# A change to a kernel

A Trainium2 kernel in raw Bass. Each change is traced through the code before it is run; then its result is given, and at the end why.

## The inputs

The reference program's inputs, by name, type and shape:

~~~text
x: float32 [4096, 128]
adj: float32 [4096, 4096]
L0_gnn_weight: float32 [128, 128]
L0_gnn_bias: float32 [128]
L1_gnn_W: float32 [128, 128]
L1_gnn_b: float32 [128]
L2_gnn_W_in: float32 [128, 128]
L2_gnn_W_out: float32 [128, 128]
L3_gnn_W1: float32 [128, 128]
L3_gnn_b1: float32 [128]
L3_gnn_W2: float32 [128, 128]
L3_gnn_b2: float32 [128]
~~~

## The kernel

This version passes the check below. Parts that the changes do not touch are left out, as marked.

~~~python
from contextlib import ExitStack
import numpy as np
import concourse.bass as bass
from concourse import mybir
from concourse.alu_op_type import AluOpType as ALU
F32 = mybir.dt.float32
F32R = mybir.dt.float32r
U32 = mybir.dt.uint32
ACT = mybir.ActivationFunctionType
AX_X = mybir.AxisListType.X
P = 128
N = 4096
NK = N // P
HALF = N // 2
HK = NK // 2
BANK = 512
# ... lines 17 to 23 stand in the diff
MIN_NORM = 1e-15
MAX_NORM = float(np.float32(1.0) - np.float32(0.004))
CLIP = float(np.float32(1.0 - 1e-7))
ARTANH_MAX_NORM = float(np.arctanh(MAX_NORM))
LN_EPS = 1e-5
DIST_EPS = 1e-10
SWEEPS = [("T", 0, 0, "ball"), ("T", 1, 0, "ball"),
          ("T", 0, 1, "swish"), ("T", 1, 1, "swish"),
          ("T", 0, 0, "swish_norm"), ("T", 1, 0, "swish_norm"),
          ("A", 0, 1, "columns"), ("A", 1, 1, "columns"),
          ("T", 0, 1, "rows"), ("T", 1, 1, "rows"),
          ("T", 0, 0, "embed"), ("T", 1, 0, "embed"),
          ("T", 0, 0, "last"), ("T", 1, 0, "last")]
NS = len(SWEEPS)
LAST = NS - 2
SUMMED = (0, 1, 6, 7)
# ... lines 40 to 46 stand in the diff
        "v": NORM_V + ["h_sum", "mx_sum", "mx_bias", "mb_sum", "floor", "h_clip"]
        + ["h_" + n for n in ARTANH_V]
        + ["hn_inv", "arg", "arg2", "cap", "mx_inv", "q", "q_sq", "x2", "xy", "xy1", "top", "left", "x2y2",
           "den", "den_floor", "den_inv", "top_q", "a", "c", "a_mx", "c_bias", "moved", "m_sum",
           "m_floor", "m_clip"] + ["m_" + n for n in ARTANH_V] + ["m_inv2", "m_scale", "out"],
        "a": ["std", "h", "hT", "h_sq", "mx_sq", "norms", "h_ln", "tanh", "m_sq", "m_norm", "m_ln"],
        "p": ["hT", "nat"]},
    "ball": {
        "v": ["s_sum", "s_floor", "s_inv", "s_scale", "u", "u_sum", "u_floor", "u_inv", "u_scale", "res"]
        + NORM_V,
        "a": ["yT", "s_sq", "s_norm", "u_sq", "u_norm", "u_tanh", "std", "out"], "p": ["nat"]},
    "swish": {"v": ["biased"], "a": ["yT", "out"], "p": ["nat"]},
# ... lines 59 to 65 stand in the diff
}
PSUM_READ = {"enter": ("v", "moved"), "ball": ("v", "u"), "swish": ("v", "biased"),
             "swish_norm": ("v", "biased"), "columns": ("v", "res"), "rows": ("v", "res"),
             "embed": ("v", "z"), "last": ("v", "out")}
OPERAND = {"enter": ("v", "out"), "ball": ("a", "out"), "swish": ("a", "out"),
           "swish_norm": ("a", "out"), "rows": ("a", "out")}
OPERAND_OF = {0: -2, 2: 0, 4: 2, 6: 4, 8: 4, 10: 8}
GV = ["neg", "eps", "sum", "total", "dlast", "scale", "operand", "places"]
# ... lines 74 to 77 left out
def step_counts():
    at = {}
    for who in "vap":
        n = 0
        for e, kind in enumerate(KINDS):
            at[who, e, "begin"] = n
            for name in STEPS[kind][who]:
# ... lines 85 to 88 left out
def graph_layers(nc, x, adj, adj_t, w_ball_t, b_ball, w_swish, b_swish, w_in, w_out, w_embed, b_embed,
                 w_last, b_last, eye, rows_dram, out):
    at = step_counts()
    first_ring, tile_at = [], {}
    n = 0
    for s, (mat, half, _, _) in enumerate(SWEEPS):
        kept = KEPT if mat == "T" else 0
        first_ring.append(n - kept)
        for t in range(kept, NK):
            tile_at[n] = NK * s + t
            n += 1
    with ExitStack() as ctx:
# ... lines 101 to 104 left out
        raw = sb("raw", [P, RAW, HALF])
# ... lines 106 to 108 left out
        operand = [sb("operand0", [P, NK, P]), sb("operand1", [P, NK, P])]
        res = sb("res", [P, NK, P])
        work = sb("work", [P, 2, HALF])
        yT, scr = work[:, 0, :], work[:, 1, :]
        split_x = sb("split_x", [P, 2, GROUP, 2, P], F32R)
        weights = {n: sb("weight_" + n, [P, P]) for n in ("ident", "ball", "swish", "in", "out", "embed", "last")}
        bias = {n: sb("bias_" + n, [P, P]) for n in ("ball", "swish", "embed", "last")}
        ball_bias = sb("ball_bias", [P, P])
        bb = sb("bb", [P, 8])
        stats = sb("stats", [P, HK, 6])
        SMALL = 40
        sm = sb("sm", [P, SMALL, HK])
        col_part = sb("col_part", [P, 2, NK])
        row_part = sb("row_part", [P, 2, NK])
        deg, pos, one, inv_sum = (sb(n, [P, NK]) for n in ("deg", "pos", "one", "inv_sum"))
        droot, dinv = sb("droot", [P, NK]), sb("dinv", [P, NK])
        z_sq = sb("z_sq", [P, NK])
        neg_sq = sb("neg_sq", [P, NK])
# ... lines 127 to 130 left out
        near_at = sb("near_at", [P, NK, TOPK], U32)
        near_w = sb("near_w", [P, NK, TOPK])
        gd = sb("gd", [P, 2, GROUP, TOPK])
        gs = sb("gs", [P, 2, 3, GROUP])
        dlast = sb("dlast", [P, NK])
# ... lines 136 to 140 left out
        near_rows = operand[1][:, 0:HK, :].rearrange("p (r t) f -> p r t f", t=TOPK)
        near_sum = operand[1][:, HK:NK, :]
        ps = ctx.enter_context(nc.psum_tensor("ps", [P, 8, BANK], F32))
        def by_tile(ap):
            return ap.rearrange("p (k f) -> p k f", f=P)
# ... lines 146 to 149 left out
        def nat(half):
            return by_tile(acc(half))
        def half_of(buf, half):
            return buf[:, half * HK:(half + 1) * HK]
        def per_node(v):
            return v.unsqueeze(2).broadcast_to([P, HK, P])
        def per_feature(v):
            return v[:, :].unsqueeze(1).broadcast_to([P, HK, P])
        raw_in = [sem(f"raw_in{i}") for i in range(RAW)]
# ... lines 159 to 180 left out
        def wait(eng, who, e, name):
            if at[who, e, name] > 0:
                eng.wait_ge(step[who], at[who, e, name])
        class Steps:
            def __init__(self, eng, who):
                self.eng, self.who, self.count = eng, who, 0
            def did(self, e, name, ins):
                assert at[self.who, e, name] == self.count + 1, (KINDS[e], name)
                self.count += 1
                ins.then_inc(step[self.who], 1)
            def own(self):
                self.eng.wait_ge(step[self.who], self.count)
        class Woven:
            def __init__(self, steps):
                self.steps, self.behind = steps, 0
                if steps is not None:
                    self.behind = next(steps, None)
            def after(self, t):
                while self.behind is not None and self.steps is not None and self.behind <= t:
                    self.behind = next(self.steps, None)
            def finish(self):
                self.after(NK)
        def apart(eng):
            eng.sem_inc(waited)
        def wait_operand(eng, s, half):
            if s >= LAST:
# ... lines 207 to 209 left out
            who, name = OPERAND[KINDS[e]]
            wait(eng, who, e, name)
        def hi_slot_free(eng, s, t, i=0):
            if NK * s + t >= HI:
                eng.wait_ge(tile_done, NK * s + t - HI + 1 + BODY * i)
        @block.sync
        def _(sp):
            sp.dma_start(res[:, 0:HK, :], x.rearrange("(k p) f -> p k f", p=P)[:, 0:HK, :]).then_inc(x_in[0], 16)
            for name, src in (("ident", eye), ("ball", w_ball_t), ("swish", w_swish), ("in", w_in),
                              ("out", w_out), ("embed", w_embed), ("last", w_last)):
                sp.dma_start(weights[name][:], src).then_inc(const_in, 16)
            for name, src in (("ball", b_ball), ("swish", b_swish), ("embed", b_embed), ("last", b_last)):
                sp.dma_start(bias[name][:], src.rearrange("(a f) -> a f", a=1).broadcast_to([P, P])
                             ).then_inc(const_in, 16)
            sp.dma_start(res[:, HK:NK, :], x.rearrange("(k p) f -> p k f", p=P)[:, HK:NK, :]).then_inc(x_in[1], 16)
# ... lines 225 to 229 left out
                    sp.wait_ge(rows_out[g % 2], 16 * (g // 2) + 16 * i)
                apart(sp)
                k = bass.ds(GROUP * g + 2 * GROUP * i, GROUP)
                sp.dma_start(rows_view[:, k, :], operand[0][:, k, :]).then_inc(rows_out[g % 2], 16)
            for s, (mat, half, _, _) in enumerate(SWEEPS):
                kept = KEPT if mat == "T" else 0
                src = {"T": adj_t, "A": adj}[mat]
# ... lines 237 to 243 stand in the diff
                                 ).then_inc(raw_in[r % RAW], 16)
                if s == LAST:
                    for t in range(kept, kept + RAW):
                        load(t)
                    store_rows(0)
                    store_rows(1)
# ... lines 250 to 266 stand in the diff
                sp.dma_start(out.rearrange("(k p) f -> p k f", p=P)[:, h * HK:(h + 1) * HK, :],
                             half_of(res, h)).then_inc(done_out, 16)
            sp.wait_ge(done_out, 32)
        @block.scalar
        def _(act):
            steps = Steps(act, "a")
            did = steps.did
            def v(i):
                return sm[:, i, :]
            def begin(e):
                for who in "vp":
# ... lines 278 to 339 stand in the diff
                    did(e, "u_tanh", nc.scalar.activation(v(16), v(15), ACT.Tanh))
                elif kind in ("swish", "swish_norm"):
                    yield 6
                    wait(act, "v", e, "biased")
                    if kind == "swish":
                        did(e, "out", nc.scalar.activation(half_of(operand[0], half), by_tile(scr), ACT.Silu))
                    else:
                        did(e, "swish", nc.scalar.activation(yT, scr, ACT.Silu))
                elif kind == "rows":
                    yield 6
                    wait(act, "v", e, "sum")
                    did(e, "droot", nc.scalar.activation(droot[:], deg[:], ACT.Sqrt))
                elif kind == "embed":
                    yield 7
# ... lines 354 to 362 stand in the diff
            nc.scalar.activation(bb[:, 1:2], bb[:, 0:1], ACT.Sqrt).then_inc(setup_a, 1)
            act.wait_ge(setup_v, 1)
            nc.scalar.activation(bb[:, 3:4], bb[:, 2:3], ACT.Tanh).then_inc(setup_a, 1)
            act.wait_ge(setup_v, 4)
            nc.scalar.activation(scr[:, 0:P], ball_bias[:], ACT.Square, accum_out=bb[:, 6:7]).then_inc(setup_a, 1)
            act.wait_ge(setup_a, 4)
            for _ in epilogue(0):
                pass
            for s, (mat, half, src, kind) in enumerate(SWEEPS):
                kept = KEPT if mat == "T" else 0
                sums = {"T": col_part, "A": row_part}[mat]
                if s == LAST:
                    for _ in epilogue(s + 1):
                        pass
                    for h in range(2):
                        sq_buf = work[:, h, :]
                        act.wait_ge(zp, ZP.index(f"zT{h}") + 1)
                        if h == 0:
                            wait(act, "v", s + 1, "end")
                            act.wait_ge(tile_done, NK * s)
# ... lines 383 to 387 left out
                    def weigh(g, i):
# ... lines 389 to 392 left out
                        nc.scalar.activation(near_w[:, k, :], gd[:, g % 2, :, :], ACT.Exp, scale=-0.5).then_inc(ga, 1)
# ... lines 394 to 396 left out
                    def leave(g, i=0):
                        for r in range(GROUP):
                            k = GROUP * g + r
                            for c in range(4):
# ... lines 401 to 404 left out
                                nc.scalar.activation(dist[k % 2][:, c * 2 * BANK:(c + 1) * 2 * BANK],
                                                     ps[:, 2 * c:2 * c + 2, :].rearrange("p b n -> p (b n)"),
                                                     ACT.Identity, bias=neg_sq[:, bass.ds(k + 2 * GROUP * i, 1)],
                                                     scale=2.0).then_inc(zz_out, 1)
# ... lines 409 to 421 left out
                def split_group(g, i=0):
                    if g in (0, NG // 2):
                        wait_operand(act, s, g // (NG // 2))
                    if NG * s + g >= 2:
                        act.wait_ge(tile_done, NK * s + GROUP * (g - 1) + BODY * i)
                    nc.scalar.copy(split_x[:, g % 2, :, 0, :], operand[src][:, bass.ds(GROUP * g + BODY * i, GROUP), :]
                                   ).then_inc(sx_hi, 1)
                def hi_part(t, i=0):
                    r = first_ring[s] + t
                    if t < kept:
                        act.wait_ge(kept_in[half][t], 16)
                        tile = kept_tiles[:, half, t, :]
                    else:
                        act.wait_ge(raw_in[r % RAW], 16 * (r // RAW + 1) + 16 * (BODY // RAW) * i)
                        tile = raw[:, r % RAW, :]
                    hi_slot_free(act, s, t, i)
                    if s in SUMMED:
                        nc.scalar.activation(hi[:, t % HI, :], tile, ACT.Identity,
                                             accum_out=sums[:, half, bass.ds(t + BODY * i, 1)]).then_inc(hi_ready, 1)
                    else:
                        nc.scalar.copy(hi[:, t % HI, :], tile).then_inc(hi_ready, 1)
# ... lines 443 to 449 stand in the diff
                    epi.after(t)
# ... lines 451 to 457 stand in the diff
            for _ in epilogue(NS + 1):
                pass
        @block.vector
        def _(dve):
            steps = Steps(dve, "v")
            def v(i):
                return sm[:, i, :]
            def did(e, name, ins):
                steps.did(e, name, ins)
                steps.own()
            def row_sum(dst, src):
                return nc.vector.tensor_reduce(dst, src, AX_X, ALU.add)
# ... lines 470 to 472 left out
            def norm_stats(e, half, behind):
                for k in range(HK):
                    ins = nc.vector.bn_stats(stats[:, k, :], res[:, half * HK + k, :])
                    if k == HK // 2 - 1:
                        yield behind
                did(e, "stats", ins)
                did(e, "diff", nc.vector.tensor_tensor(v(0), stats[:, :, 1], stats[:, :, 4], ALU.subtract))
                did(e, "msum", nc.vector.tensor_tensor(v(1), stats[:, :, 1], stats[:, :, 4], ALU.add))
                did(e, "vsum", nc.vector.tensor_tensor(v(2), stats[:, :, 2], stats[:, :, 5], ALU.add))
# ... lines 482 to 491 stand in the diff
                did(e, pre + "inv", nc.vector.reciprocal(v(17), v(16)))
                did(e, pre + "ratio", nc.vector.tensor_tensor(v(18), v(15), v(17), ALU.mult))
                did(e, pre + "sq", nc.vector.tensor_tensor(v(20), u, u, ALU.mult))
                did(e, pre + "p1", nc.vector.tensor_scalar(v(21), v(20), 1.0 / 7, 1.0 / 5, ALU.mult, ALU.add))
                did(e, pre + "p2", nc.vector.tensor_tensor(v(21), v(21), v(20), ALU.mult))
                did(e, pre + "p3", nc.vector.scalar_tensor_tensor(v(21), v(21), 1.0 / 3, v(20), ALU.add, ALU.mult))
                did(e, pre + "p4", nc.vector.scalar_tensor_tensor(v(21), v(21), 1.0, u, ALU.add, ALU.mult))
                did(e, pre + "small", nc.vector.tensor_scalar(v(22), u, 0.1, None, ALU.is_lt))
                wait(dve, "a", e, pre + "ln")
                did(e, pre + "gap", nc.vector.scalar_tensor_tensor(v(23), v(19), -0.5, v(21), ALU.mult, ALU.add))
                did(e, pre + "pick", nc.vector.tensor_tensor(v(23), v(23), v(22), ALU.mult))
                did(e, pre + "artanh", nc.vector.scalar_tensor_tensor(dst, v(19), 0.5, v(23), ALU.mult, ALU.add))
            def enter(e, half):
                yield 0
# ... lines 506 to 528 stand in the diff
                did(e, "q", nc.vector.tensor_tensor(v(28), v(27), v(28), ALU.mult))
                did(e, "q_sq", nc.vector.tensor_tensor(v(29), v(28), v(28), ALU.mult))
                did(e, "x2", nc.vector.tensor_tensor(v(29), v(29), v(10), ALU.mult))
                did(e, "xy", nc.vector.tensor_tensor(v(30), v(28), v(13), ALU.mult))
                did(e, "xy1", nc.vector.tensor_scalar(v(30), v(30), 2.0, 1.0, ALU.mult, ALU.add))
                did(e, "top", nc.vector.tensor_scalar(v(31), v(30), bb[:, 6:7], None, ALU.add))
                did(e, "left", nc.vector.tensor_scalar(v(32), v(29), -1.0, 1.0, ALU.mult, ALU.add))
                did(e, "x2y2", nc.vector.tensor_scalar(v(33), v(29), bb[:, 6:7], None, ALU.mult))
                did(e, "den", nc.vector.tensor_tensor(v(33), v(33), v(30), ALU.add))
                did(e, "den_floor", nc.vector.tensor_scalar(v(33), v(33), MIN_NORM, None, ALU.max))
                did(e, "den_inv", nc.vector.reciprocal(v(34), v(33)))
# ... lines 540 to 561 stand in the diff
                did(e, "pos", nc.vector.tensor_scalar(pos[:], total[:], 0.0, None, ALU.is_gt))
                did(e, "masked", nc.vector.tensor_tensor(inv_sum[:], total[:], pos[:], ALU.mult))
                did(e, "one", nc.vector.tensor_scalar(one[:], pos[:], -1.0, 1.0, ALU.mult, ALU.add))
                did(e, "safe", nc.vector.tensor_tensor(inv_sum[:], inv_sum[:], one[:], ALU.add))
                did(e, "inv", nc.vector.reciprocal(inv_sum[:], inv_sum[:]))
            def epilogue(e):
                kind, half = KINDS[e], e % 2
# ... lines 569 to 580 stand in the diff
                    did(e, "s_scale", nc.vector.scalar_tensor_tensor(v(12), v(11), ARTANH_MAX_NORM, v(12), ALU.min, ALU.mult))
# ... lines 582 to 609 stand in the diff
                    inverse_sums(e, row_part, deg)
# ... lines 611 to 623 stand in the diff
                                                                   ALU.mult, ALU.max))
                    yield 7
                    wait(dve, "a", e, "z_sq")
                    did(e, "z_sum", row_sum(half_of(z_sq, half), by_tile(yT)))
                elif kind == "last":
# ... lines 629 to 641 stand in the diff
            nc.vector.reciprocal(bb[:, 4:5], bb[:, 2:3]).then_inc(setup_v, 1)
            dve.wait_ge(setup_v, 2)
            dve.wait_ge(setup_a, 3)
            nc.vector.scalar_tensor_tensor(bb[:, 5:6], bb[:, 3:4], MAX_NORM, bb[:, 4:5], ALU.min, ALU.mult).then_inc(setup_v, 1)
            dve.wait_ge(setup_v, 3)
            nc.vector.tensor_scalar(ball_bias[:], bias["ball"][:], bb[:, 5:6], None, ALU.mult).then_inc(setup_v, 1)
            dve.wait_ge(setup_v, 4)
# ... lines 649 to 651 left out
            def sum_near(r, k, i=0):
                kk = k + GROUP * i
                dst = near_sum[:, bass.ds(kk - HK * (k >= HK), 1), :]
                for t in range(TOPK):
                    w = near_w[:, bass.ds(kk, 1), t]
                    if t == 0:
                        dve.wait_ge(fetched[r], 16 * TOPK * (k // GROUP + 1) + 16 * TOPK * i)
                        ins = nc.vector.tensor_scalar(dst, near_rows[:, r, t:t + 1, :], w, None, ALU.mult)
                    else:
                        dve.wait_ge(near_done, TOPK * k + t + TOPK * GROUP * i)
                        ins = nc.vector.scalar_tensor_tensor(dst, near_rows[:, r, t:t + 1, :], w, dst, ALU.mult, ALU.add)
                    ins.then_inc(near_done, 1)
            for s, (mat, half, src, kind) in enumerate(SWEEPS):
                kept = KEPT if mat == "T" else 0
                if s == LAST:
# ... lines 667 to 678 left out
                    def settle_a(g, i):
# ... lines 680 to 683 left out
                        nc.vector.tensor_scalar(gd[:, b, :, :], gd[:, b, :, :], DIST_EPS, None, ALU.add).then_inc(gv, 1)
                    def settle_b(g, i):
# ... lines 686 to 690 left out
                        nc.vector.tensor_tensor(gs[:, b, 0, :], gs[:, b, 0, :], deg[:, k], ALU.add).then_inc(gv, 1)
                    def settle_c(g, i):
# ... lines 693 to 696 left out
                        nc.vector.reciprocal(dlast[:, k], gs[:, b, 1, :]).then_inc(gv, 1)
                        dve.wait_ge(gv, base + 5)
                        nc.vector.tensor_tensor(gs[:, b, 2, :], dlast[:, k], droot[:, k], ALU.mult).then_inc(gv, 1)
                        dve.wait_ge(gv, base + 6)
                        for r in range(GROUP):
                            tile = operand[0][:, bass.ds(k0 + r, 1), :]
                            ins = nc.vector.tensor_scalar(tile, tile, gs[:, b, 2, r:r + 1], None, ALU.mult)
                        ins.then_inc(gv, 1)
# ... lines 705 to 729 left out
                def split_group(g, i=0):
                    dve.wait_ge(sx_hi, NG * s + g + 1 + (BODY // GROUP) * i)
                    nc.vector.tensor_tensor(split_x[:, g % 2, :, 1, :], operand[src][:, bass.ds(GROUP * g + BODY * i, GROUP), :],
                                            split_x[:, g % 2, :, 0, :].bitcast(F32), ALU.subtract).then_inc(sx_lo, 1)
                def lo_part(t, i=0):
                    tile = kept_tiles[:, half, t, :] if t < kept else raw[:, (first_ring[s] + t) % RAW, :]
                    dve.wait_ge(hi_ready, NK * s + t + 1 + BODY * i)
                    if NK * s + t >= LO:
                        dve.wait_ge(tile_done, NK * s + t - LO + 1 + BODY * i)
# ... lines 739 to 764 stand in the diff
                pass
        @block.gpsimd
        def _(pool):
            nc.gpsimd.memset(pick_half[:], -0.5).then_inc(setup_g, 1)
            nc.gpsimd.memset(two_rows[:].bitcast(F32), 0.0).then_inc(setup_g, 1)
            pool.wait_ge(setup_g, 2)
            nc.gpsimd.memset(two_rows[0:1, :].bitcast(F32), 1.0).then_inc(setup_g, 1)
            nc.gpsimd.memset(two_rows[32:33, :].bitcast(F32), 1.0).then_inc(setup_g, 1)
            def stage(g, i=0):
# ... lines 774 to 776 left out
                for part in range(2):
                    ins = nc.gpsimd.tensor_copy(split_x[:, g % 2, :, part, :], by_tile(zT[:, part, cols].bitcast(F32)))
                ins.then_inc(z_staged, 1)
            pool.wait_ge(zv, 2)
            pool.wait_ge(tile_done, NK * LAST)
# ... lines 782 to 789 left out
            for k in range(NK):
# ... lines 791 to 797 left out
        def _(pe):
            steps = Steps(pe, "p")
            def epilogue(e):
                kind, half = KINDS[e], e % 2
                bank_half = 1 if kind == "enter" else half
                if kind == "enter":
                    yield 3
                    wait(pe, "a", e, "h")
                    if e == 1:
                        wait(pe, "v", 0, "moved")
                    for k in range(HK):
                        ins = nc.tensor.transpose(nat(1)[:, k, :], by_tile(scr)[:, k, :], weights["ident"][:])
                    steps.did(e, "hT", ins)
# ... lines 811 to 823 stand in the diff
                                           start=True, stop=True, skip_group_check=True)
                steps.did(e, "nat", ins)
            pe.wait_ge(const_in, 16 * CONSTS)
            for _ in epilogue(0):
                pass
            for s, (mat, half, src, kind) in enumerate(SWEEPS):
                if s == LAST:
# ... lines 831 to 833 left out
                    for h in range(2):
                        wait(pe, "v", s + h, "leaky")
                        wait(pe, "v", s + h, "z")
                        for k in range(HK):
                            ins = nc.tensor.transpose(nat(h)[:, k, :], z[:, h * HK + k, :], weights["ident"][:])
                        ins.then_inc(zp, 1)
                    for h in range(2):
                        pe.wait_ge(za, ZA.index(f"sq{h}") + 1)
                        pe.wait_ge(zv, h + 1)
                        for b in range(4):
                            ins = nc.tensor.matmul(ps[:, 4 * h + b, :], pick_half[:], work[:, h, b * BANK:(b + 1) * BANK],
                                                   start=True, stop=True)
                        ins.then_inc(zp, 1)
                    pe.wait_ge(zv, len(ZV))
                    pe.wait_ge(za, len(ZA))
                    def distances(g, i=0):
                        pe.wait_ge(z_staged, g + 1 + 2 * i)
                        for r in range(GROUP):
                            k = GROUP * g + r
                            for c in range(4):
                                if k >= 1:
                                    pe.wait_ge(zz_out, 4 * (k - 1) + c + 1 + 8 * GROUP * i)
                                for b in (2 * c, 2 * c + 1):
# ... lines 857 to 861 left out
                                    ins = nc.tensor.matmul(ps[:, b, :], z_hi, zT[:, 0, cols], start=False, stop=True)
                                ins.then_inc(zz_done, 1)
# ... lines 864 to 870 left out
                elif s >= LAST:
                    pe.wait_ge(zz_out, 4 * NK)
                else:
                    who, name = PSUM_READ[KINDS[s]]
                    wait(pe, who, s, name)
                def products(t, i=0):
                    g = t // GROUP
                    if t % GROUP == 0:
                        pe.wait_ge(sx_lo, NG * s + g + 1 + (BODY // GROUP) * i)
                    pe.wait_ge(hi_ready, NK * s + t + 1 + BODY * i)
                    pe.wait_ge(lo_ready, NK * s + t + 1 + BODY * i)
                    x_hi, x_lo = split_x[:, g % 2, t % GROUP, 0, :], split_x[:, g % 2, t % GROUP, 1, :]
                    tile_hi, tile_lo = hi[:, t % HI, :], lo[:, t % LO, :]
                    for j, (w, tile) in enumerate(((x_hi, tile_lo), (x_hi, tile_hi), (x_lo, tile_hi))):
                        for b in range(4):
                            ins = nc.tensor.matmul(ps[:, 4 * half + b, :], w, tile[:, b * BANK:(b + 1) * BANK],
# ... lines 887 to 898 stand in the diff
def kernel(x, adj, L0_gnn_weight, L0_gnn_bias, L1_gnn_W, L1_gnn_b, L2_gnn_W_in, L2_gnn_W_out,
           L3_gnn_W1, L3_gnn_b1, L3_gnn_W2, L3_gnn_b2):
    import concourse.bacc as bacc
    from concourse.bass_utils import run_bass_kernel_spmd
    arrays = {
        "x": x, "adj": adj, "adj_t": np.asarray(adj).T, "w_ball_t": np.asarray(L0_gnn_weight).T,
# ... lines 905 to 909 left out
    args = [nc.dram_tensor(n, a.shape, F32, kind="ExternalInput").ap() for n, a in arrays.items()]
    rows_dram = nc.dram_tensor("rows", (N, P), F32, kind="Internal").ap()
    out = nc.dram_tensor("out", (N, P), F32, kind="ExternalOutput").ap()
# ... lines 913 to 915 left out
~~~

## The check

Each version is built for the chip and then run in the instruction-level simulator with its race detector on. The run must end, and the outputs must be finite and agree with the reference within bounds. A version can fail by a data race, a semaphore race, a deadlock, NaN or inf, wrong values, a read of memory that it has not written, or a refusal by the build. The simulator fills memory that was never written with NaN and refuses most reads of bytes that still belong to an earlier tile. The race detector takes semaphore waits and drains, with what follows from them, as order. Queue order serves between TensorE's matmuls and transposes, except in the row-tile case below; on another engine it does not order a compute instruction's write after an earlier compute instruction's read, whatever the distance. It also counts as data races, when nothing orders them, two engines on one PSUM bank and 32-partition quadrant, reads included; two matmuls from different row tiles of one tiling mode into one bank and quadrant; and two Pool instructions in which different Q7 cores both read or both write the same 16 partitions, the cores being counted from each operand's start partition. A wait on an engine's compute instruction covers its earlier compute instructions. Most reads of SBUF or PSUM bytes last written under another tensor's name are refused, padding included.

## Change 1, to the kernel above

~~~diff
--- before.py
+++ after.py
@@ -17,7 +17,8 @@
 GROUP = 4
 NG = NK // GROUP
 BODY = 8
-LOOPS = NK // BODY - 1
+PEELED = 16
+LOOPS = (NK - PEELED) // BODY
 RAW, HI, LO = 4, 4, 2
 KEPT = 2
 TOPK = 4
@@ -40,7 +41,7 @@
 KINDS = ["enter", "enter"] + [s[3] for s in SWEEPS]
 WEIGHT = {"enter": "ball", "ball": "ident", "swish": "swish", "swish_norm": "swish", "columns": "out",
           "rows": "in", "embed": "embed", "last": "last"}
-NORM_V = ["stats", "diff", "msum", "vsum", "dsq", "var", "vareps", "rstd", "shift"]
+NORM_V = ["stats", "diff", "msum", "vsum", "dsq", "var", "vareps", "rstd", "shift", "normed"]
 ARTANH_V = ["plus", "minus", "inv", "ratio", "sq", "p1", "p2", "p3", "p4", "small", "gap", "pick", "artanh"]
 STEPS = {
     "enter": {
@@ -59,7 +60,7 @@
     "swish_norm": {"v": ["biased", "res"] + NORM_V, "a": ["yT", "swish", "std", "out"], "p": ["nat"]},
     "columns": {"v": ["sum", "pos", "masked", "one", "safe", "inv", "res"], "a": ["yT"], "p": ["nat"]},
     "rows": {"v": ["sum", "pos", "masked", "one", "safe", "inv", "dinv", "res"] + NORM_V
-             + ["rstd_d", "shift_d"],
+             [:-1] + ["rstd_d", "shift_d", "normed"],
              "a": ["yT", "droot", "std", "out"], "p": ["nat"]},
     "embed": {"v": ["z", "leaky", "z_sum"], "a": ["yT", "z_sq"], "p": ["nat"]},
     "last": {"v": ["biased", "out"], "a": ["yT"], "p": ["near", "nat"]},
@@ -237,7 +238,7 @@
                 def load(t, i=0):
                     r = first_ring[s] + t
                     if r >= RAW:
-                        before = tile_at[r - RAW] if t < BODY else NK * s + t - RAW
+                        before = tile_at[r - RAW] if t < PEELED else NK * s + t - RAW
                         sp.wait_ge(lo_ready, before + 1 + BODY * i)
                     sp.dma_start(raw[:, r % RAW, :],
                                  src[bass.ds((t + BODY * i) * P, P), half * HALF:(half + 1) * HALF]
@@ -250,17 +251,17 @@
                     with sp.Fori(0, NG // 2 - 1) as i:
                         store_rows(2, i)
                         store_rows(3, i)
-                    for t in range(kept + RAW, BODY):
+                    for t in range(kept + RAW, PEELED):
                         load(t)
                 else:
-                    for t in range(BODY):
+                    for t in range(PEELED):
                         if t >= kept:
                             load(t)
                         elif s < 2:
                             sp.dma_start(kept_tiles[:, half, t, :], src[t * P:(t + 1) * P, half * HALF:(half + 1) * HALF]
                                          ).then_inc(kept_in[half][t], 16)
                 with sp.Fori(0, LOOPS) as i:
-                    for t in range(BODY, 2 * BODY):
+                    for t in range(PEELED, PEELED + BODY):
                         load(t, i)
             for h in range(2):
                 wait(sp, "v", NS + h, "out")
@@ -278,62 +279,62 @@
                     wait(act, who, e, "begin")
                 if e > 0:
                     steps.own()
-            def normalise(e, dst, half, name, behind):
+            def normalise(e, dst, name, behind):
                 wait(act, "v", e, "vareps")
                 did(e, "std", nc.scalar.activation(v(6), v(5), ACT.Sqrt))
                 yield behind
-                wait(act, "v", e, "shift_d" if KINDS[e] == "rows" else "shift")
-                for k in range(HK):
-                    ins = nc.scalar.activation(dst[:, k, :], res[:, half * HK + k, :], ACT.Relu,
-                                               bias=sm[:, 8, k:k + 1], scale=sm[:, 7, k:k + 1])
-                    if k == HK // 2 - 1:
-                        yield behind + 1
-                did(e, name, ins)
+                wait(act, "v", e, "normed")
+                did(e, name, nc.scalar.activation(dst, by_tile(scr), ACT.Relu))
             def epilogue(e):
                 kind, half = KINDS[e], e % 2
                 if kind == "enter":
                     yield 1
                     begin(e)
-                    yield from normalise(e, by_tile(scr), half, "h", 2)
-                    yield 5
+                    yield from normalise(e, by_tile(scr), "h", 3)
+                    yield 6
                     wait(act, "p", e, "hT")
                     did(e, "hT", nc.scalar.copy(yT, acc(1)))
                     steps.own()
                     did(e, "h_sq", nc.scalar.activation(scr, scr, ACT.Square))
-                    yield 6
+                    yield 8
                     wait(act, "v", e, "h_sum")
                     wait(act, "p", e, "nat")
                     did(e, "mx_sq", nc.scalar.activation(scr, acc(1), ACT.Square))
+                    yield 9
                     wait(act, "v", e, "mx_sum")
                     did(e, "norms", nc.scalar.activation(sm[:, 11:13, :], sm[:, 9:11, :], ACT.Sqrt))
-                    yield 7
+                    yield 10
                     wait(act, "v", e, "h_ratio")
                     did(e, "h_ln", nc.scalar.activation(v(19), v(18), ACT.Ln))
+                    yield 11
                     wait(act, "v", e, "arg2")
                     did(e, "tanh", nc.scalar.activation(v(27), v(26), ACT.Tanh))
+                    yield 14
                     wait(act, "v", e, "moved")
                     did(e, "m_sq", nc.scalar.activation(yT, scr, ACT.Square))
                     wait(act, "v", e, "m_sum")
                     did(e, "m_norm", nc.scalar.activation(v(11), v(9), ACT.Sqrt))
+                    yield 15
                     wait(act, "v", e, "m_ratio")
                     did(e, "m_ln", nc.scalar.activation(v(19), v(18), ACT.Ln))
                     return
-                if kind == "last":
-                    yield 7
+                yield 10 if kind == "last" else 2
                 begin(e)
                 act.wait_ge(tile_done, NK * (e - 1))
                 if kind == "last":
                     wait(act, "p", e, "near")
                 did(e, "yT", nc.scalar.copy(yT, acc(half)))
                 if kind == "ball":
-                    yield 6
+                    yield 5
                     wait(act, "p", e, "nat")
                     did(e, "s_sq", nc.scalar.activation(scr, acc(half), ACT.Square))
+                    yield 6
                     wait(act, "v", e, "s_sum")
                     did(e, "s_norm", nc.scalar.activation(v(10), v(9), ACT.Sqrt))
+                    yield 8
                     wait(act, "v", e, "u")
                     did(e, "u_sq", nc.scalar.activation(yT, scr, ACT.Square))
-                    yield 7
+                    yield 9
                     wait(act, "v", e, "u_sum")
                     did(e, "u_norm", nc.scalar.activation(v(14), v(13), ACT.Sqrt))
                     wait(act, "v", e, "u_floor")
@@ -354,9 +355,9 @@
                     wait(act, "v", e, "leaky")
                     did(e, "z_sq", nc.scalar.activation(by_tile(yT), half_of(z, half), ACT.Square))
                 if kind in ("ball", "swish_norm", "rows"):
-                    yield 7
+                    yield {"ball": 13, "swish_norm": 10, "rows": 11}[kind]
                     dst = operand[0 if kind == "rows" else 1]
-                    yield from normalise(e, half_of(dst, half), half, "out", 7)
+                    yield from normalise(e, half_of(dst, half), "out", {"ball": 15, "swish_norm": 12, "rows": 13}[kind])
             act.wait_ge(const_in, 16 * CONSTS)
             nc.scalar.activation(ball_bias[:], bias["ball"][:], ACT.Square, accum_out=bb[:, 0:1]).then_inc(setup_a, 1)
             act.wait_ge(setup_a, 1)
@@ -443,7 +444,7 @@
                 if s == LAST:
                     act.wait_ge(zz_done, 4 * NK)
                 epi = Woven(None if s == LAST else epilogue(s + 1))
-                for t in range(BODY):
+                for t in range(PEELED):
                     if t % GROUP == 0:
                         split_group(t // GROUP)
                     hi_part(t)
@@ -451,7 +452,7 @@
                 epi.finish()
                 wait_operand(act, s, 1)
                 with act.Fori(0, LOOPS) as i:
-                    for t in range(BODY, 2 * BODY):
+                    for t in range(PEELED, PEELED + BODY):
                         if t % GROUP == 0:
                             split_group(t // GROUP, i)
                         hi_part(t, i)
@@ -482,10 +483,17 @@
                 did(e, "dsq", nc.vector.tensor_tensor(v(3), v(0), v(0), ALU.mult))
                 did(e, "var", nc.vector.scalar_tensor_tensor(v(4), v(3), P / 4.0, v(2), ALU.mult, ALU.add))
                 did(e, "vareps", nc.vector.tensor_scalar(v(5), v(4), 1.0 / P, LN_EPS, ALU.mult, ALU.add))
-                yield behind + 1
+                yield behind + 2
                 wait(dve, "a", e, "std")
                 did(e, "rstd", nc.vector.reciprocal(v(7), v(6)))
                 did(e, "shift", nc.vector.scalar_tensor_tensor(v(8), v(1), -0.5, v(7), ALU.mult, ALU.mult))
+                if KINDS[e] == "rows":
+                    did(e, "rstd_d", nc.vector.tensor_tensor(v(7), v(7), half_of(dinv, half), ALU.mult))
+                    did(e, "shift_d", nc.vector.tensor_tensor(v(8), v(8), half_of(dinv, half), ALU.mult))
+                for k in range(HK):
+                    ins = nc.vector.tensor_scalar(by_tile(scr)[:, k, :], res[:, half * HK + k, :], sm[:, 7, k:k + 1],
+                                                  sm[:, 8, k:k + 1], ALU.mult, ALU.add)
+                did(e, "normed", ins)
             def artanh(e, pre, u, dst):
                 did(e, pre + "plus", nc.vector.tensor_scalar(v(15), u, 1.0, None, ALU.add))
                 did(e, pre + "minus", nc.vector.tensor_scalar(v(16), u, -1.0, 1.0, ALU.mult, ALU.add))
@@ -506,23 +514,25 @@
                 begin(e)
                 dve.wait_ge(x_in[half], 16)
                 yield from norm_stats(e, half, 1)
-                yield 5
+                yield 6
                 wait(dve, "a", e, "h_sq")
                 did(e, "h_sum", row_sum(v(9), by_tile(scr)))
-                yield 6
+                yield 8
                 wait(dve, "a", e, "mx_sq")
                 did(e, "mx_sum", row_sum(v(10), by_tile(scr)))
+                yield 9
                 did(e, "mx_bias", nc.vector.tensor_tensor(by_tile(scr), nat(1), per_feature(ball_bias), ALU.mult))
                 did(e, "mb_sum", row_sum(v(13), by_tile(scr)))
                 wait(dve, "a", e, "norms")
                 did(e, "floor", nc.vector.tensor_scalar(sm[:, 11:13, :], sm[:, 11:13, :], MIN_NORM, None, ALU.max))
                 did(e, "h_clip", nc.vector.tensor_scalar(v(14), v(11), CLIP, None, ALU.min))
-                yield 7
+                yield 10
                 artanh_h = v(24)
                 artanh(e, "h_", v(14), artanh_h)
                 did(e, "hn_inv", nc.vector.reciprocal(v(25), v(11)))
                 did(e, "arg", nc.vector.tensor_tensor(v(25), v(25), v(12), ALU.mult))
                 did(e, "arg2", nc.vector.tensor_tensor(v(26), v(25), artanh_h, ALU.mult))
+                yield 11
                 wait(dve, "a", e, "tanh")
                 did(e, "cap", nc.vector.tensor_scalar(v(27), v(27), MAX_NORM, None, ALU.min))
                 did(e, "mx_inv", nc.vector.reciprocal(v(28), v(12)))
@@ -540,22 +550,28 @@
                 did(e, "top_q", nc.vector.tensor_tensor(v(31), v(31), v(28), ALU.mult))
                 did(e, "a", nc.vector.tensor_tensor(v(31), v(31), v(34), ALU.mult))
                 did(e, "c", nc.vector.tensor_tensor(v(32), v(32), v(34), ALU.mult))
+                yield 12
                 did(e, "a_mx", nc.vector.tensor_tensor(by_tile(scr), nat(1), per_node(v(31)), ALU.mult))
+                yield 13
                 did(e, "c_bias", nc.vector.tensor_tensor(by_tile(yT), per_feature(ball_bias), per_node(v(32)), ALU.mult))
                 did(e, "moved", nc.vector.tensor_tensor(scr, scr, yT, ALU.add))
+                yield 14
                 wait(dve, "a", e, "m_sq")
                 did(e, "m_sum", row_sum(v(9), by_tile(yT)))
                 wait(dve, "a", e, "m_norm")
+                yield 15
                 did(e, "m_floor", nc.vector.tensor_scalar(v(11), v(11), MIN_NORM, None, ALU.max))
                 did(e, "m_clip", nc.vector.tensor_scalar(v(14), v(11), MAX_NORM, None, ALU.min))
                 artanh(e, "m_", v(14), v(24))
                 did(e, "m_inv2", nc.vector.reciprocal(v(25), v(11)))
                 did(e, "m_scale", nc.vector.tensor_tensor(v(25), v(25), v(24), ALU.mult))
                 did(e, "out", nc.vector.tensor_tensor(half_of(operand[0], half), by_tile(scr), per_node(v(25)), ALU.mult))
-            def add_rows(half, src, scale):
+            def add_rows(half, src, scale, behind):
                 for k in range(HK):
                     ins = nc.vector.scalar_tensor_tensor(res[:, half * HK + k, :], src[:, k, :], scale[:, k:k + 1],
                                                          res[:, half * HK + k, :], ALU.mult, ALU.add)
+                    if k == HK // 2 - 1:
+                        yield behind
                 return ins
             def inverse_sums(e, parts, total):
                 did(e, "sum", nc.vector.tensor_tensor(total[:], parts[:, 0, :], parts[:, 1, :], ALU.add))
@@ -569,12 +585,13 @@
                 if kind == "enter":
                     yield from enter(e, half)
                     return
-                yield 5
+                yield 9 if kind == "last" else 4
                 begin(e)
                 if kind == "ball":
-                    yield 6
+                    yield 5
                     wait(dve, "a", e, "s_sq")
                     did(e, "s_sum", row_sum(v(9), by_tile(scr)))
+                    yield 6
                     wait(dve, "a", e, "s_norm")
                     did(e, "s_floor", nc.vector.tensor_scalar(v(11), v(10), MIN_NORM, None, ALU.max))
                     did(e, "s_inv", nc.vector.reciprocal(v(12), v(11)))
@@ -582,28 +599,32 @@
                     for k in range(HK):
                         ins = nc.vector.tensor_scalar(by_tile(scr)[:, k, :], nat(half)[:, k, :], 0.0, sm[:, 12, k:k + 1],
                                                       ALU.max, ALU.mult)
+                        if k == HK // 2 - 1:
+                            yield 7
                     did(e, "u", ins)
-                    yield 7
+                    yield 8
                     wait(dve, "a", e, "u_sq")
                     did(e, "u_sum", row_sum(v(13), by_tile(yT)))
+                    yield 9
                     wait(dve, "a", e, "u_norm")
                     did(e, "u_floor", nc.vector.tensor_scalar(v(15), v(14), MIN_NORM, None, ALU.max))
                     did(e, "u_inv", nc.vector.reciprocal(v(17), v(15)))
                     wait(dve, "a", e, "u_tanh")
                     did(e, "u_scale", nc.vector.scalar_tensor_tensor(v(18), v(16), MAX_NORM, v(17), ALU.min, ALU.mult))
-                    did(e, "res", add_rows(half, by_tile(scr), v(18)))
+                    did(e, "res", (yield from add_rows(half, by_tile(scr), v(18), 10)))
                 elif kind in ("swish", "swish_norm"):
                     wait(dve, "p", e, "nat")
                     did(e, "biased", nc.vector.tensor_tensor(by_tile(scr), nat(half), per_feature(bias["swish"]), ALU.add))
                     if kind == "swish_norm":
-                        yield 6
+                        yield 7
                         wait(dve, "a", e, "swish")
                         did(e, "res", nc.vector.tensor_tensor(half_of(res, half), half_of(res, half), by_tile(yT), ALU.add))
                 elif kind == "columns":
                     wait(dve, "p", e, "nat")
                     dve.wait_ge(hi_ready, NK * 2)
                     inverse_sums(e, col_part, deg)
-                    did(e, "res", add_rows(half, nat(half), half_of(inv_sum, half)))
+                    yield 6
+                    did(e, "res", (yield from add_rows(half, nat(half), half_of(inv_sum, half), 8)))
                 elif kind == "rows":
                     wait(dve, "p", e, "nat")
                     dve.wait_ge(hi_ready, NK * 8)
@@ -611,13 +632,16 @@
                     yield 6
                     wait(dve, "a", e, "droot")
                     did(e, "dinv", nc.vector.reciprocal(dinv[:], droot[:]))
-                    did(e, "res", add_rows(half, nat(half), half_of(inv_sum, half)))
+                    yield 7
+                    did(e, "res", (yield from add_rows(half, nat(half), half_of(inv_sum, half), 8)))
                 elif kind == "embed":
                     wait(dve, "p", e, "nat")
                     for k in range(HK):
                         n_ = half * HK + k
                         ins = nc.vector.scalar_tensor_tensor(by_tile(scr)[:, k, :], nat(half)[:, k, :], dinv[:, n_:n_ + 1],
                                                              bias["embed"][:], ALU.mult, ALU.add)
+                        if k == HK // 2 - 1:
+                            yield 5
                     did(e, "z", ins)
                     yield 6
                     did(e, "leaky", nc.vector.scalar_tensor_tensor(half_of(z, half), by_tile(scr), 0.1, by_tile(scr),
@@ -629,13 +653,12 @@
                     did(e, "biased", nc.vector.tensor_tensor(half_of(res, half), half_of(res, half),
                                                              per_feature(bias["last"]), ALU.add))
                     wait(dve, "p", e, "nat")
-                    did(e, "out", add_rows(half, nat(half), half_of(dlast, half)))
+                    yield 12
+                    did(e, "out", (yield from add_rows(half, nat(half), half_of(dlast, half), 13)))
                 if kind in ("ball", "swish_norm", "rows"):
-                    yield 7
-                    yield from norm_stats(e, half, 7)
-                    if kind == "rows":
-                        did(e, "rstd_d", nc.vector.tensor_tensor(v(7), v(7), half_of(dinv, half), ALU.mult))
-                        did(e, "shift_d", nc.vector.tensor_tensor(v(8), v(8), half_of(dinv, half), ALU.mult))
+                    first = {"ball": 11, "swish_norm": 8, "rows": 9}[kind]
+                    yield first
+                    yield from norm_stats(e, half, first + 1)
             dve.wait_ge(setup_a, 2)
             nc.vector.tensor_scalar(bb[:, 2:3], bb[:, 1:2], MIN_NORM, None, ALU.max).then_inc(setup_v, 1)
             dve.wait_ge(setup_v, 1)
@@ -739,26 +762,26 @@
                     nc.vector.tensor_tensor(lo[:, t % LO, :], tile, hi[:, t % HI, :].bitcast(F32), ALU.subtract
                                             ).then_inc(lo_ready, 1)
                 epi = Woven(None if s == LAST else epilogue(s + 1))
-                for t in range(BODY):
+                for t in range(PEELED):
                     if t % GROUP == 0:
                         split_group(t // GROUP)
                     lo_part(t)
+                    if s == LAST and t >= BODY and t % 2 == 1:
+                        sum_near((t - BODY) // 2, (t - BODY) // 2)
                     if s == LAST + 1 and t % 2 == 1:
-                        r = t // 2
-                        sum_near(r, HK - GROUP + r)
-                    if s <= LAST:
-                        epi.after(t)
+                        if t == BODY + 1:
+                            wait(dve, "p", s + 1, "near")
+                        sum_near(t // 2 % GROUP, HK - GROUP + t // 2)
+                    epi.after(t)
                 epi.finish()
-                if s == LAST + 1:
-                    wait(dve, "p", s + 1, "near")
                 with dve.Fori(0, LOOPS) as i:
-                    for t in range(BODY, 2 * BODY):
+                    for t in range(PEELED, PEELED + BODY):
                         if t % GROUP == 0:
                             split_group(t // GROUP, i)
                         lo_part(t, i)
                         if s >= LAST and t % 2 == 1:
-                            r = (t - BODY) // 2
-                            sum_near(r, r + HK * (s - LAST), i)
+                            r = (t - PEELED) // 2
+                            sum_near(r, r + GROUP + HK * (s - LAST), i)
             for r in range(GROUP):
                 sum_near(r, NK - GROUP + r)
             for _ in epilogue(NS + 1):
@@ -811,13 +834,14 @@
                     yield 5
                     wait(pe, "a", e, "hT")
                 else:
-                    yield 7 if kind == "last" else 3
+                    yield 8 if kind == "last" else 1
                     if kind == "last":
                         pe.wait_ge(near_done, TOPK * HK * (half + 1))
                         for k in range(HK):
                             ins = nc.tensor.matmul(nat(half)[:, k, :], near_sum[:, k, :], weights["ident"][:],
                                                    start=False, stop=True, skip_group_check=True)
                         steps.did(e, "near", ins)
+                        yield 10
                     wait(pe, "a", e, "yT")
                 for k in range(HK):
                     ins = nc.tensor.matmul(nat(bank_half)[:, k, :], by_tile(yT)[:, k, :], weights[WEIGHT[kind]][:],
@@ -887,12 +911,12 @@
                                                    start=(t == 0 and j == 0), stop=True, skip_group_check=True)
                     ins.then_inc(tile_done, 1)
                 epi = Woven(None if s == LAST else epilogue(s + 1))
-                for t in range(BODY):
+                for t in range(PEELED):
                     products(t)
                     epi.after(t)
                 epi.finish()
                 with pe.Fori(0, LOOPS) as i:
-                    for t in range(BODY, 2 * BODY):
+                    for t in range(PEELED, PEELED + BODY):
                         products(t, i)
             for _ in epilogue(NS + 1):
                 pass
~~~

### Trace

1. The hunks in order.
 - Constants: `PEELED = 16`, `LOOPS = (32 - 16) // 8 = 2`.
 - Step tables: `NORM_V` gains "normed"; "rows" ends `rstd_d, shift_d, normed`.
 - Sync: peeled loads run to t=15 and the loop covers t=16..23 for i=0,1 (`raw`, `lo_ready`).
 - Scalar: `normalise` becomes one Relu from `scr`; epilogue slots are renumbered and the peeled range grows.
 - Vector: `norm_stats` writes `scr` as "normed"; `add_rows` becomes a generator; slots are renumbered; `sum_near` moves; `epi.after(t)` now also runs in the last sweep.
 - Tensor: yields become 1, or 8 and 10 for "last"; the peeled range grows.

2. Step order. `NORM_V` followed on the next line by `[:-1]` is a subscript inside the braces. The "rows" order is therefore rstd, shift, rstd_d, shift_d, normed, and the code calls `did` in that order. In `did(e, "res", (yield from add_rows(...)))` the argument runs before `did` does, so the asserted count holds.

3. Rings. In the loop t=16..23 with `BODY * i`, 8 is a multiple of RAW=4, HI=4 and LO=2, and 8/4=2 groups keeps `g % 2`. Tiles 16..31 are covered. In `load`, t=16 waits on tile 12, past `kept`, so `NK * s + t - RAW` is exact; below 16 `tile_at` is used. Group 4 is now traced inside the loop, so `g in (0, NG // 2)` emits `wait_operand` there too. For s below LAST it waits on a step count already met after `wait_operand(act, s, 1)`. The branch for `s >= LAST` is left out.

4. Is "normed" a new race on `scr`? In "ball" the scalar reader `u_sq` was awaited by `wait(dve, "a", e, "u_sq")`, and the vector reads in `add_rows` are closed by `did`, which calls `own()`. In "swish_norm" the scalar reader is awaited through "swish". In "enter" the Relu is in place, behind `wait(act, "v", e, "normed")`, and the transposes wait on "h". Both scalars of the new `tensor_scalar` are fp32 `[P, 1]` columns of `sm`, written by awaited steps. These places hold.

5. How far may one engine run while another stands still? `after(t)` emits its code behind slot t's own work.
 - `lo_part(t)` needs `hi_ready` t and `tile_done` of t-2.
 - `hi_part(t)` needs `tile_done` of t-4.
 - `products(t)` needs `lo_ready` t+1, counted in the sweep.

 So with Vector stopped after slot d, TensorE reaches `after(d)` and no further, and Scalar reaches d+4. With TensorE stopped after p, Vector reaches p+2 and Scalar p+4. With Scalar stopped after a, both others reach a. A waiter is safe if its producer's slot lies within that reach.

6. "enter" under that rule.
 - Scalar 1 waits vareps (Vector 1); Vector 3 waits std (Scalar 1); Scalar 3 waits normed (Vector 3).
 - TensorE 3 waits h (Scalar 3); Scalar 6 waits hT (TensorE 3); TensorE 5 waits the scalar hT at 6, inside 5+4.
 - Scalar 8 waits nat (TensorE 5); Vector 8, 9 and 11 wait Scalar 8, 9 and 11.
 - Scalar 14 waits moved (Vector 13); Scalar 15 waits m_ratio (Vector 15).

 All are within reach.

7. The middle kinds.
 - All: TensorE 1 waits yT at Scalar 2, within 1+4.
 - "ball": Vector 5 waits Scalar 5, Scalar 8 waits u (Vector 7), Scalar 13 waits vareps (Vector 12), Vector 14 waits std (13), Scalar 15 waits normed (14).
 - "swish_norm": 4, 6, 7, 9, 10, 11, 12 in turn.
 - "rows": sum 4, droot 6, dinv 6, vareps 10, std 11, normed 12, out 13.
 - "embed": z 5, leaky 6, z_sq 7, z_sum 7.
 - "swish" and "columns" wait nat at Vector 4, which TensorE issues at 1.

 None reaches ahead.

8. `sum_near`. Sweep 12 takes k=0..3 at t=9, 11, 13, 15, then 4..7 and 8..11 in the loop. Sweep 13 takes 12..15 at t=1..7, 16..19 at t=9..15, 20..27 in the loop, and 28..31 after it. Every node comes once and in order, so `near_done, TOPK * k + t + ...` matches. Rewriting `near_sum` from k=16 is held by `if t == BODY + 1: wait(dve, "p", s + 1, "near")`; TensorE does "near" in `after(8)`, needing 4*16=64 counts, complete after Vector's t=7. No cycle there.

9. "last", e=14, in sweep 13. Does every wait stay within reach?
 - TensorE: `yield 8`, "near", the new `yield 10`, then `wait(pe, "a", e, "yT")` and "nat". So "nat" is issued in `after(10)`, behind `products(10)`.
 - Scalar: `yield 10`, waits "near" (TensorE 8), then yT; `hi_part(10)` needs only tile 6 done. Reachable.
 - Vector: `yield 9 if kind == "last" else 4`, `begin(e)`, "biased", then `wait(dve, "p", e, "nat")`, and only after it `yield 12`. The wait therefore sits in `after(9)`, ahead of `lo_part(10)`.

10. Numbers for that point. After Vector's slot 9, `lo_ready` stands at 32*13+10 = 426. Vector then blocks on "nat". TensorE finishes `products(9)`; its `after(9)` does nothing because `behind` is 10. `products(10)` waits `lo_ready` >= 427. Only `lo_part(10)` supplies that, and it is queued behind Vector's wait; "nat" is queued behind `products(10)`. Could another line raise either semaphore? `lo_ready` is raised only in `lo_part`, and "nat" only by TensorE's `did`. Before the change Vector ran no `after` in this sweep and waited in `finish`, after all of its peeled tiles; TensorE's epilogue came at slot 7. The new `epi.after(t)` exposes the order.

11. Weighing. The remaining places closed. The cycle in sweep 13 holds on every schedule, since both queues are in program order and no timing enters. Nothing earlier shows a race or wrong data. The forecast is a deadlock between Vector's wait for "nat" at slot 9 and TensorE's wait for `lo_ready` at tile 10.

Verdict before the run: it deadlocks (chance of passing: 3 in 100).

### Result

The version deadlocked.

~~~text
DeadlockException: Deadlock detected!
simulate(): machine quiescent with 40 timeline(s) still parked — deadlock:
  core 0 I-15079: parked on SemWait { wait: SyncWait { sync_type: semaphore, id: 112, ant_name: Some("lo_ready"), wait_mode: sem_ge_imm, wait_value: Some(427), wait_reg: None }, receive_overhead_ns: 29 }
  core 0 I-1972: parked on SemWait { wait: SyncWait { sync_type: semaphore, id: 112, ant_name: Some("lo_ready"), wait_mode: sem_ge_imm, wait_value: Some(427), wait_reg: N
~~~

## Trying a fix

Steps 9 and 10 found this: the message's `lo_ready` value 427 is 32*13+10+1, due from `lo_part(10)`. `products(10)` and `load(14)` both ask for it; the message is cut before naming more. Vector's "nat" wait must move behind its `yield 12`.

~~~diff
--- before.py
+++ after.py
@@ -653,6 +653,6 @@
                     did(e, "biased", nc.vector.tensor_tensor(half_of(res, half), half_of(res, half),
                                                              per_feature(bias["last"]), ALU.add))
+                    yield 12
                     wait(dve, "p", e, "nat")
-                    yield 12
                     did(e, "out", (yield from add_rows(half, nat(half), half_of(dlast, half), 13)))
                 if kind in ("ball", "swish_norm", "rows"):
~~~

Vector now issues `lo_part(10)` to `lo_part(12)` before waiting, so `products(10)` can finish and TensorE can issue "nat" in `after(10)`. Scalar's yT at slot 10 needs nothing from Vector past slot 7. `add_rows` still follows the wait, and step counts are unchanged; the last epilogue, run without slots, keeps its order. The remaining risk is a later race or a fault in left-out lines that the deadlock hid. Chance of passing: 90 in 100.

The patched version passed the check.

The pass confirms that the deadlock is gone and that no fault it hid shows in the simulator; the patched version was not run on a chip. It cures the cycle: the printed order gives up nothing, since `add_rows` already stood behind `yield 12`. "needs nothing from Vector past slot 7" is false: "near" is issued in `after(8)`, behind `products(8)`, which needs `lo_part(8)` from slot 8. The wait need not stand as late as slot 12: slot 10 also lets `lo_part(10)` go first.

## Why change 1 failed

The rule comes from the code: each queue holds its waits in program order, so a wait must not precede work that its producer needs. Before the change, `if s <= LAST:` kept Vector's wait behind all peeled tiles of the last sweep.

A chip would hang too (not run): the Trainium skill's page on debugging hangs lists an unsatisfiable set of semaphore waits as a cause.

The trace in hindsight. The forecast of a deadlock was right. Steps 9 and 10 decided it, and what they decide holds: the first placed the two engines' lines by slot, the second gave the count. Step 9's "needs only tile 6 done" leaves out `load(10)`, which `hi_part(10)` also awaits; that load waits for `lo_part(6)`, so the reach is the same. Step 5's last sentence is false as a general rule, because it stops one engine at a time. If Vector after slot 4 waited on TensorE's slot 4, TensorE after slot 3 on Scalar's slot 7, and Scalar after slot 5 on Vector's slot 5, each wait would lie within reach and the three would still deadlock. The run of the patched version met no such cycle. Step 3's "already met" for `wait_operand` rests partly on left-out lines, and the gather side of `sum_near` in step 8 is left out as well. The patched version alters only the wait's position and passes, so the run also bears on the doubts closed in steps 2 to 8, as far as the simulator tests them. The trace did not name Sync's `load(14)`, which waits on the same tile.

To carry over. When epilogue steps are woven into a tile loop at new slots, check for each wait that the waiting engine has already issued all of its own work that the producer needs before signalling, whether directly or through another engine's waits. A yield placed just after a wait instead of before it can close a cycle.
